# Reordering the Vector engine's statistics chain: mean, variance and edge-fill writes, and the block-1 weight split

A Trainium2 kernel in raw Bass, reviewed for correctness before it was run.

## The reference

~~~python
import numpy as np
import jax
import jax.numpy as jnp
def _softmax(x, axis=-1):
    return jax.nn.softmax(x, axis=axis)
def _gelu(x):
    return jax.nn.gelu(x, approximate=True)
def _silu(x):
    return jax.nn.silu(x)
def _sigmoid(x):
    return jax.nn.sigmoid(x)
def _layernorm(x, axis=-1, eps=1e-5):
    m = jnp.mean(x, axis=axis, keepdims=True)
    v = jnp.var(x, axis=axis, keepdims=True)
    return (x - m) / jnp.sqrt(v + eps)
def _scatter_add(tgt, idx, src, axis=0):
    return tgt.at[idx].add(src)
def _segment_sum(src, seg, n):
    return jax.ops.segment_sum(src, seg, n)
kernel_name = 'mk_conv_preact_d2_conv_nchw32_6c2059'
def setup_inputs(seed: int = 0):
    np.random.seed(seed)
    _w = jnp.asarray
    def _rec_inputs():
        import jax
        import jax.numpy as jnp
        _gk = jax.random.key(seed)
        x = -0.0002928 + 1 * jax.random.normal(jax.random.fold_in(_gk, 1), (8, 32, 128, 128), jnp.float32)
        return x
    x = _rec_inputs()
    def _L0_conv_setup():
        import jax, jax.numpy as jnp
        import numpy as np
        key = jax.random.key(seed)
        k1, k2, k3 = jax.random.split(key, 3)
        x = jax.random.normal(k1, (8, 32, 128, 128), dtype=jnp.float32)
        weight = jax.random.normal(k2, (32, 32, 3, 3), dtype=jnp.float32)
        bias = jax.random.normal(k3, (32,), dtype=jnp.float32)
        return {'x': x, 'weight': weight, 'bias': bias, 'stride': 1, 'padding': 1}
    _L0_conv_all = _L0_conv_setup()
    _L0_conv_in = {k: v for k, v in _L0_conv_all.items() if k in ('weight', 'bias', )}
    del _L0_conv_all
    def _L1_conv_setup():
        import jax, jax.numpy as jnp
        import numpy as np
        B, C_IN, H, W = (16, 32, 256, 256)
        C_OUT, KH, KW = (32, 3, 3)
        STRIDE = (1, 1)
        PADDING = (1, 1)
        key = jax.random.key(seed)
        kx, kw = jax.random.split(key)
        x = jax.random.normal(kx, (B, C_IN, H, W), dtype=jnp.float32)
        fan_in = C_IN * KH * KW
        bound = float(np.sqrt(6.0 / fan_in))
        weight = jax.random.uniform(kw, (C_OUT, C_IN, KH, KW), dtype=jnp.float32, minval=-bound, maxval=bound)
        bias = jnp.zeros((C_OUT,), dtype=jnp.float32)
        return {'x': x, 'weight': weight, 'bias': bias}
    _L1_conv_all = _L1_conv_setup()
    _L1_conv_in = {k: v for k, v in _L1_conv_all.items() if k in ('weight', 'bias', )}
    del _L1_conv_all
    return {
        "x": x,
        "L0_conv_weight": _L0_conv_in["weight"],
        "L0_conv_bias": _L0_conv_in["bias"],
        "L1_conv_weight": _L1_conv_in["weight"],
        "L1_conv_bias": _L1_conv_in["bias"],
    }
def reference(x, L0_conv_weight, L0_conv_bias, L1_conv_weight, L1_conv_bias):
    import jax
    import jax.numpy as jnp
    def _L0_conv_ref(x, weight, bias, stride, padding):
        import jax, jax.numpy as jnp
        import numpy as np
        B, C, H, W = x.shape
        O, _, K, _ = weight.shape
        fft_H = 2 ** int(np.ceil(np.log2(H + K - 1)))
        fft_W = 2 ** int(np.ceil(np.log2(W + K - 1)))
        px = jnp.pad(x, ((0, 0), (0, 0), (0, fft_H - H), (0, fft_W - W)))
        fx = jnp.fft.fft2(px, norm='ortho')
        pw = jnp.pad(weight, ((0, 0), (0, 0), (0, fft_H - K), (0, fft_W - K)))
        wf = jnp.fft.fft2(pw, norm='ortho')
        fout = jnp.einsum('bihw,oihw->bohw', fx, wf)
        sp = jnp.fft.ifft2(fout, norm='ortho').real
        out_h = (H + 2 * padding - K) // stride + 1
        out_w = (W + 2 * padding - K) // stride + 1
        sh = (fft_H - out_h) // 2
        sw = (fft_W - out_w) // 2
        out = sp[:, :, sh:sh + out_h, sw:sw + out_w]
        return out + bias[None, :, None, None]
    def _L1_conv_ref(x, weight, bias):
        import jax, jax.numpy as jnp
        import numpy as np
        B, C_IN, H, W = (16, 32, 256, 256)
        C_OUT, KH, KW = (32, 3, 3)
        STRIDE = (1, 1)
        PADDING = (1, 1)
        out = jax.lax.conv_general_dilated(x, weight, window_strides=STRIDE, padding=[(PADDING[0], PADDING[0]), (PADDING[1], PADDING[1])], dimension_numbers=('NCHW', 'OIHW', 'NCHW'))
        return out + bias[None, :, None, None]
    def _gn(v, G=16, eps=1e-5):
        B_, C_, H_, W_ = v.shape
        g = v.reshape(B_, G, C_ // G, H_, W_)
        m = jnp.mean(g, axis=(2, 3, 4), keepdims=True)
        s = jnp.var(g, axis=(2, 3, 4), keepdims=True)
        return ((g - m) / jnp.sqrt(s + eps)).reshape(v.shape)
    def _ln_c(v, eps=1e-6):
        m = jnp.mean(v, axis=1, keepdims=True)
        s = jnp.var(v, axis=1, keepdims=True)
        return (v - m) / jnp.sqrt(s + eps)
    def _ln_t(v, eps=1e-5):
        m = jnp.mean(v, axis=-1, keepdims=True)
        s = jnp.var(v, axis=-1, keepdims=True)
        return (v - m) / jnp.sqrt(s + eps)
    def _to_tokens(v):
        B_, C_, H_, W_ = v.shape
        return v.reshape(B_, C_, H_ * W_).transpose(0, 2, 1)
    def _from_tokens(t, like):
        B_, C_, H_, W_ = like.shape
        return t.transpose(0, 2, 1).reshape(B_, C_, H_, W_)
    x = x + _L0_conv_ref(_gn(x), L0_conv_weight, L0_conv_bias, 1, 1)
    x = x + _L1_conv_ref(_gn(x), L1_conv_weight, L1_conv_bias)
    return x
_drawn_inputs = setup_inputs
def setup_inputs(seed=0):
    import zlib
    import numpy as np
    out = dict(_drawn_inputs(seed))
    spreads = {'L1_conv_bias': (0.0, 0.1)}
    factors = {}
    for name, (base, spread) in spreads.items():
        noise = np.random.default_rng([zlib.crc32(name.encode()), seed]).standard_normal(out[name].shape)
        drawn = base * np.exp(spread * noise) if base else spread * noise
        out[name] = jnp.asarray(drawn.astype(out[name].dtype))
    for name, factor in factors.items():
        out[name] = (out[name] * factor).astype(out[name].dtype)
    return out
~~~

## The kernel before

This version passed the check below.

~~~python
from contextlib import ExitStack
import concourse.bass as bass
from concourse import mybir
F32 = mybir.dt.float32
F32R = mybir.dt.float32r
ALU = mybir.AluOpType
ACT = mybir.ActivationFunctionType
P = 128
SIDE = 65
CELLS = SIDE * SIDE
OUT = 64
VALID = OUT * OUT
REG = 34
SRC = SIDE - REG
EPS = 1e-5
FFT_SCALE = 1.0 / 256.0
PAD_K = CELLS / VALID
L0_ROWS = [(0, 12), (12, 11), (23, 11)]
L1_ROWS = 8
CH1 = OUT // L1_ROWS
HD_ROWS = [(0, 9)] + [(9 + 8 * k, 8) for k in range(7)]
PIECES = [(0, 12), (12, 34), (34, 48), (48, SIDE)]
STATS = [(0, 12, 0, REG, 0), (12, 11, 0, REG, 1), (23, 11, 0, REG, 1),
         (0, 12, REG, SIDE - REG, 0), (12, 11, REG, SIDE - REG, 1), (23, 11, REG, SIDE - REG, 1),
         (34, 7, 0, SIDE, 2), (41, 7, 0, SIDE, 2), (48, 6, 0, SIDE, 3), (54, 6, 0, SIDE, 3), (60, 5, 0, SIDE, 3)]
ORDER = sorted(range(len(STATS)), key=lambda k: STATS[k][4])
N0 = len(L0_ROWS)
EARLY = 5
EARLY2 = 6
FIRST_AT = 1
ROOT_AT = 6
SUMS_AT = 4
CONSTS0, CONSTS1 = 4, 2
WARM = (32, 12, 14, 16)
PRODUCTS = ("hh", "hl", "lh")
def conv_blocks(nc, x, w0, w1, ident, g, bias0, bias1, out):
    images = x.shape[0]
    with ExitStack() as ctx:
        def sb(name, shape, dt=F32):
            return ctx.enter_context(nc.sbuf_tensor(name, shape, dt))
        def ps(name, shape):
            return ctx.enter_context(nc.psum_tensor(name, shape, F32))
        def sem(name):
            return ctx.enter_context(nc.semaphore(name))
        xs = [sb(f"x_{p}", [P, SIDE, SIDE]) for p in range(2)]
        hi1 = [sb(f"hi1_{p}", [P, SIDE, SIDE], F32R) for p in range(2)]
        lo1 = [sb(f"lo1_{p}", [P, SIDE, SIDE], F32R) for p in range(2)]
        hl0 = sb("hl0", [P, 2, REG + 1, REG + 1], F32R)
        w0_base, w1_base = sb("w0_base", [P, 512]), sb("w1_base", [P, 512])
        identity = sb("identity", [P, 512])
        w_scaled = sb("w_scaled", [P, 512])
        w0_hi, w0_lo = sb("w0_hi", [P, 512], F32R), sb("w0_lo", [P, 512], F32R)
        w1_hi = [sb(f"w1_hi_{p}", [P, 512], F32R) for p in range(2)]
        w1_lo = [sb(f"w1_lo_{p}", [P, 512], F32R) for p in range(2)]
        group = sb("group", [P, P])
        b0, b1 = sb("b0", [P, 1]), sb("b1", [P, 1])
        b0_2, b0_sq = sb("b0_2", [P, 1]), sb("b0_sq", [P, 1])
        bn = [sb(f"bn_{p}", [P, len(STATS), 6]) for p in range(2)]
        mv = sb("mv", [P, 2])
        mom = sb("mom", [P, 4])
        tmp = sb("tmp", [P, 8])
        neg_mean0 = sb("neg_mean0", [P, 1])
        neg_mean1 = [sb(f"neg_mean1_{p}", [P, 1]) for p in range(2)]
        out_bias = [sb(f"out_bias_{p}", [P, 1]) for p in range(2)]
        var, std, rstd = sb("var", [P, 2]), sb("std", [P, 2]), sb("rstd", [P, 2])
        zeros = sb("zeros", [P, 512], mybir.dt.bfloat16)
        stage = sb("stage", [P, CH1 // 2, 2 * 512])
        ps1 = ps("ps1", [P, 4, 512])
        ps0 = ps("ps0", [P, N0, 512])
        psg = ps("psg", [P, 4])
        consts0_in, consts1_in = sem("consts0_in"), sem("consts1_in")
        zeros_ready = sem("zeros_ready")
        x_in = [[sem(f"x_in_{p}_{q}") for q in range(len(PIECES))] for p in range(2)]
        dve_done = sem("dve_done")
        moments, sums = sem("moments"), sem("sums")
        var_ready, std_ready = sem("var_ready"), sem("std_ready")
        mean1 = sem("mean1")
        hi0_ready, operands0, w1_ready = sem("hi0_ready"), sem("operands0"), sem("w1_ready")
        conv0 = sem("conv0")
        hd1_ready, lo1_ready = sem("hd1_ready"), sem("lo1_ready")
        conv1, evicted = sem("conv1"), sem("evicted")
        stored = [sem(f"stored_{k}") for k in range(CH1 // 2)]
        block = ctx.enter_context(nc.Block())
        loops = (images - 2) // 2
        def sums_at(j, par):
            return SUMS_AT + int(isinstance(j, int) and 2 * j + par == 0)
        @block.sync
        def _(sp):
            def load(j, par, behind=False, pieces=range(len(PIECES))):
                for q in pieces:
                    r0, r1 = PIECES[q]
                    if behind:
                        split = 1 + min(k for k, (first, rows) in enumerate(HD_ROWS) if first + rows >= r1)
                        sp.wait_ge(lo1_ready, CH1 * (2 * j + par - 2) + split)
                    sp.dma_start(xs[par][:, r0:r1, :].rearrange("p y x -> p (y x)"),
                                 x[2 * j + par, :, r0 * SIDE:r1 * SIDE]).then_inc(x_in[par][q], 16)
            def store(j, par, k, c0, c1):
                sp.wait_ge(evicted, CH1 * (2 * j + par) + 2 * k + c1)
                sp.dma_start(out[2 * j + par, :, (2 * k + c0) * 512:(2 * k + c1) * 512],
                             stage[:, k, c0 * 512:c1 * 512]).then_inc(stored[k], 16)
            load(0, 0)
            for dst, src in ((group, g), (b0, bias0), (b1, bias1), (w0_base, w0)):
                sp.dma_start(dst[:], src).then_inc(consts0_in, 16)
            load(0, 1)
            for dst, src in ((w1_base, w1), (identity, ident)):
                sp.dma_start(dst[:], src).then_inc(consts1_in, 16)
            load(1, 0, behind=True)
            def step(j, par, ahead, last=False):
                for k in range(CH1 // 2 - 1):
                    store(j, par, k, 0, 2)
                if ahead:
                    load(j + 1 + par, 1 - par, behind=True, pieces=[0])
                if last:
                    store(j, par, CH1 // 2 - 1, 0, 1)
                    store(j, par, CH1 // 2 - 1, 1, 2)
                else:
                    store(j, par, CH1 // 2 - 1, 0, 2)
                if ahead:
                    load(j + 1 + par, 1 - par, behind=True, pieces=range(1, len(PIECES)))
            with sp.Fori(0, loops - 1) as j:
                step(j, 0, True)
                step(j, 1, True)
            step(loops - 1, 0, True)
            step(loops - 1, 1, False)
            step(loops, 0, False)
            step(loops, 1, False, last=True)
            for k in range(CH1 // 2):
                sp.wait_ge(stored[k], 16 * (images + int(k == CH1 // 2 - 1)))
        @block.vector
        def _(dve):
            SETUP, SOURCE, SUMMED, CHAIN = 3, 4, 9, 10
            CHAIN_OF = {(True, True): CHAIN, (True, False): CHAIN - 1, (False, True): CHAIN - 2}
            count = {"base": 0, "n": 0}
            def begin(base):
                count.update(base=base, n=0)
            def done(ins):
                count["n"] += 1
                ins.then_inc(dve_done, 1)
            def settle():
                dve.wait_ge(dve_done, count["base"] + count["n"])
            def end(steps):
                assert count["n"] == steps, (count, steps)
            def aggregate(par):
                settle()
                nc.vector.memset(tmp[:, 0:1], 0.0)
                done(nc.vector.bn_aggr(mv[:], bn[par][:].rearrange("p k s -> p (k s)")))
                settle()
            def source_stats(j, par, which):
                X = xs[par]
                seen = -1
                for k in which:
                    r0, rows, c0, cols, piece = STATS[k]
                    if piece > seen:
                        dve.wait_ge(x_in[par][piece], 16 * (j + 1))
                        seen = piece
                    stats = nc.vector.bn_stats(bn[par][:, k, :], X[:, r0:r0 + rows, c0:c0 + cols])
                return stats
            def source_moments(j, par, base, which=ORDER):
                begin(base)
                done(source_stats(j, par, which))
                aggregate(par)
                done(nc.vector.tensor_scalar(mom[:, 0:1], mv[:, 0:1], PAD_K, None, ALU.mult))
                done(nc.vector.scalar_tensor_tensor(tmp[:, 0:1], mv[:, 0:1], mv[:, 0:1], mv[:, 1:2], ALU.mult, ALU.add))
                settle()
                nc.vector.tensor_scalar(mom[:, 2:3], tmp[:, 0:1], PAD_K, None, ALU.mult).then_inc(moments, 1)
                end(SOURCE)
            def summed_moments(j, par, base, last=False):
                begin(base)
                n = 2 * j + par
                X = xs[par]
                for k, (r0, rows) in enumerate(L0_ROWS):
                    dve.wait_ge(conv0, N0 * n + k + 1)
                    area = X[:, r0:r0 + rows, 0:REG]
                    done(nc.vector.tensor_tensor(area, area, ps0[:, k, 0:rows * REG].rearrange("p (y x) -> p y x", x=REG),
                                                 ALU.add))
                settle()
                nc.vector.memset(X[0:64, 0:1, 0:REG], 0.0)
                nc.vector.memset(X[0:32, 1:REG, 0:1], 0.0)
                done(nc.vector.memset(X[64:96, 0:REG, 0:1], 0.0))
                settle()
                for k, (r0, rows) in enumerate(L0_ROWS):
                    stats = nc.vector.bn_stats(bn[par][:, k, :], X[:, r0:r0 + rows, 0:REG])
                done(stats)
                aggregate(par)
                done(nc.vector.tensor_scalar(mom[:, 1:2], mv[:, 0:1], PAD_K, b0[:, 0:1], ALU.mult, ALU.add))
                done(nc.vector.scalar_tensor_tensor(tmp[:, 0:1], mv[:, 0:1], mv[:, 0:1], mv[:, 1:2], ALU.mult, ALU.add))
                settle()
                done(nc.vector.tensor_scalar(tmp[:, 1:2], mom[:, 1:2], b0_2[:, 0:1], b0_sq[:, 0:1], ALU.mult,
                                             ALU.subtract))
                settle()
                square = nc.vector.scalar_tensor_tensor(mom[:, 3:4], tmp[:, 0:1], PAD_K, tmp[:, 1:2], ALU.mult, ALU.add)
                if last:
                    square.then_inc(moments, 1)
                end(SUMMED)
            def chain(s, one, zero, base):
                begin(base)
                if one:
                    j1, par = one
                    n1 = 2 * j1 + par
                if zero:
                    j0, par0 = zero
                    n0 = 2 * j0 + par0
                dve.wait_ge(sums, s + 1)
                if zero:
                    nc.vector.tensor_scalar(neg_mean0[:], psg[:, 0:1], -1.0, None, ALU.mult)
                if one:
                    wait_before(evicted, CH1, j1, par)
                    nc.vector.tensor_tensor(neg_mean1[par][:], b0[:], psg[:, 1:2], ALU.subtract)
                    nc.vector.tensor_tensor(out_bias[par][:], b1[:], psg[:, 1:2], ALU.add)
                done(nc.vector.tensor_copy(tmp[:, 0:2], psg[:, 0:2]))
                settle()
                done(nc.vector.tensor_tensor(tmp[:, 2:4], tmp[:, 0:2], tmp[:, 0:2], ALU.mult))
                settle()
                done(nc.vector.tensor_tensor(tmp[:, 4:6], psg[:, 2:4], tmp[:, 2:4], ALU.subtract))
                settle()
                nc.vector.tensor_scalar(var[:], tmp[:, 4:6], 0.0, EPS, ALU.max, ALU.add).then_inc(var_ready, 1)
                if one:
                    X = xs[par]
                    for p0, p1, edge in ((0, 64, X[0:64, 0, :]), (64, 128, X[64:128, SIDE - 1, :]),
                                         (0, 32, X[0:32, 1:SIDE, 0]), (64, 96, X[64:96, 0:SIDE - 1, 0]),
                                         (32, 64, X[32:64, 1:SIDE, SIDE - 1]), (96, 128, X[96:128, 0:SIDE - 1, SIDE - 1])):
                        mean = neg_mean1[par][p0:p1, 0:1].broadcast_to([p1 - p0, edge.shape[1]])
                        fill = nc.vector.tensor_scalar(edge, mean, -1.0, None, ALU.mult)
                    fill.then_inc(mean1, 1)
                dve.wait_ge(std_ready, s + 1)
                r = tmp[:, 0:2]
                done(nc.vector.reciprocal(r, std[:]))
                settle()
                done(nc.vector.scalar_tensor_tensor(tmp[:, 2:4], r, -0.5, r, ALU.mult, ALU.mult))
                settle()
                done(nc.vector.tensor_tensor(tmp[:, 4:6], tmp[:, 2:4], var[:], ALU.mult))
                settle()
                done(nc.vector.scalar_tensor_tensor(rstd[:], tmp[:, 4:6], 1.5, r, ALU.add, ALU.mult))
                settle()
                def operands_of_block0():
                    X = xs[par0]
                    z = hl0[:].bitcast(F32)
                    def zero_padding(part):
                        nc.vector.memset(z[64:128, part, REG - 1:REG, 0:REG], 0.0)
                        nc.vector.memset(z[32:64, part, 0:REG, REG - 1:REG], 0.0)
                        return nc.vector.memset(z[96:128, part, 0:REG - 1, REG - 1:REG], 0.0)
                    done(nc.vector.tensor_scalar(w0_hi[:], w0_base[:], rstd[:, 0:1], None, ALU.mult))
                    dve.wait_ge(hi0_ready, n0 + 1)
                    zero_padding(0).then_inc(operands0, 1)
                    settle()
                    nc.vector.scalar_tensor_tensor(w0_lo[:], w0_base[:], rstd[:, 0:1], w0_hi[:].bitcast(F32), ALU.mult,
                                                   ALU.subtract).then_inc(operands0, 1)
                    dve.wait_ge(operands0, 3 * n0 + 1)
                    done(nc.vector.scalar_tensor_tensor(hl0[:, 1, 0:REG, 0:REG], X[:, SRC:SIDE, SRC:SIDE],
                                                        neg_mean0[:, 0:1], hl0[:, 0, 0:REG, 0:REG].bitcast(F32), ALU.add,
                                                        ALU.subtract))
                    settle()
                    zero_padding(1).then_inc(operands0, 1)
                def weights_of_block1():
                    done(nc.vector.scalar_tensor_tensor(w_scaled[:], w1_base[:], rstd[:, 1:2], identity[:], ALU.mult,
                                                        ALU.add))
                    settle()
                    wait_before(conv1, CH1, j1, par)
                    nc.vector.tensor_copy(w1_hi[par][:], w_scaled[:]).then_inc(w1_ready, 1)
                    dve.wait_ge(w1_ready, 2 * n1 + 1)
                    nc.vector.tensor_tensor(w1_lo[par][:], w_scaled[:], w1_hi[par][:].bitcast(F32),
                                            ALU.subtract).then_inc(w1_ready, 1)
                if zero:
                    operands_of_block0()
                if one:
                    weights_of_block1()
                end(CHAIN_OF[bool(zero), bool(one)])
            def wait_before(s, per, j, par):
                if not (isinstance(j, int) and j == 0):
                    dve.wait_ge(s, per * (2 * j + par - 1))
            nc.vector.memset(zeros[:], 0.0).then_inc(zeros_ready, 1)
            nc.vector.memset(hl0[:].bitcast(F32), 0.0)
            nc.vector.memset(mom[:], 0.0)
            source_moments(0, 0, 0)
            begin(SOURCE)
            dve.wait_ge(consts0_in, CONSTS0 * 16)
            done(nc.vector.tensor_scalar(w0_base[:], w0_base[:], FFT_SCALE, None, ALU.mult))
            done(nc.vector.tensor_scalar(b0_2[:], b0[:], 2.0, None, ALU.mult))
            done(nc.vector.tensor_tensor(b0_sq[:], b0[:], b0[:], ALU.mult))
            settle()
            at = SOURCE + SETUP
            chain(0, None, (0, 0), at)
            at += CHAIN_OF[True, False]
            source_stats(0, 1, ORDER[:EARLY])
            summed_moments(0, 0, at, last=True)
            at += SUMMED
            dve.wait_ge(consts1_in, CONSTS1 * 16)
            chain(1, (0, 0), None, at)
            at += CHAIN_OF[False, True]
            source_moments(0, 1, at, ORDER[EARLY:])
            at += SOURCE
            chain(2, None, (0, 1), at)
            source_stats(1, 0, ORDER[:EARLY2])
            first = at + CHAIN_OF[True, False]
            def step(j, par, two):
                n = 2 * j + par
                at = first + (SUMMED + SOURCE + CHAIN) * n
                summed_moments(j + par, 1 - par, at, last=not two)
                if two:
                    started = EARLY2 if isinstance(n, int) and n == 0 else 0
                    source_moments(j + 1, par, at + SUMMED, ORDER[started:])
                chain(n + 3, (j + par, 1 - par), (j + 1, par) if two else None, at + SUMMED + (SOURCE if two else 0))
            step(0, 0, True)
            with dve.Fori(0, loops - 1) as j:
                step(j, 1, True)
                step(j + 1, 0, True)
            step(loops - 1, 1, True)
            step(loops, 0, False)
        @block.scalar
        def _(act):
            def root(s):
                act.wait_ge(var_ready, s + 1)
                nc.scalar.activation(std[:], var[:], ACT.Sqrt).then_inc(std_ready, 1)
            def high0(j, par):
                nc.scalar.activation(hl0[:, 0, 0:REG, 0:REG], xs[par][:, SRC:SIDE, SRC:SIDE], ACT.Identity,
                                     bias=neg_mean0[:, 0:1]).then_inc(hi0_ready, 1)
            def high1(j, par, k):
                n = 2 * j + par
                if k == 0:
                    act.wait_ge(mean1, n + 1)
                    if not (isinstance(j, int) and j == 0):
                        act.wait_ge(conv1, CH1 * (n - 1))
                r0, rows = HD_ROWS[k]
                src = xs[par][:, r0:r0 + rows, :]
                nc.scalar.activation(hi1[par][:, r0:r0 + rows, :], src, ACT.Identity, bias=neg_mean1[par][:, 0:1])
                nc.scalar.activation(src, src, ACT.Identity, bias=neg_mean1[par][:, 0:1]).then_inc(hd1_ready, 1)
            def evict(j, par, k):
                n = 2 * j + par
                act.wait_ge(conv1, CH1 * n + k + 1)
                if k % 2 == 0 and not (isinstance(n, int) and n == 0):
                    act.wait_ge(stored[k // 2], 16 * n)
                nc.scalar.activation(stage[:, k // 2, 512 * (k % 2):512 * (k % 2) + 512], ps1[:, k % 4, :], ACT.Identity,
                                     bias=out_bias[par][:, 0:1]).then_inc(evicted, 1)
            root(0)
            high0(0, 0)
            root(1)
            for k in range(CH1):
                if k == ROOT_AT:
                    root(2)
                    high0(0, 1)
                high1(0, 0, k)
            def step(j, par, one, two):
                at = sums_at(j, par)
                for k in range(CH1):
                    evict(j, par, k)
                    if k == at and one:
                        root(2 * j + par + 3)
                    if k >= at and one:
                        for part in range(CH1 * (k - at) // (CH1 - at), CH1 * (k + 1 - at) // (CH1 - at)):
                            high1(j + par, 1 - par, part)
                            if part == 0 and two:
                                high0(j + 1, par)
            step(0, 0, True, True)
            with act.Fori(0, loops - 1) as j:
                step(j, 1, True, True)
                step(j + 1, 0, True, True)
            step(loops - 1, 1, True, True)
            step(loops, 0, True, False)
            step(loops, 1, False, False)
        @block.gpsimd
        def _(pool):
            def low1(j, par):
                n = 2 * j + par
                for k, (r0, rows) in enumerate(HD_ROWS):
                    pool.wait_ge(hd1_ready, CH1 * n + k + 1)
                    if k == 0 and not (isinstance(j, int) and j == 0):
                        pool.wait_ge(conv1, CH1 * (n - 1))
                    part = slice(r0, r0 + rows)
                    nc.gpsimd.tensor_tensor(lo1[par][:, part, :], xs[par][:, part, :],
                                            hi1[par][:, part, :].bitcast(F32), ALU.subtract).then_inc(lo1_ready, 1)
            low1(0, 0)
            low1(0, 1)
            with pool.Fori(1, images // 2) as j:
                low1(j, 0)
                low1(j, 1)
        @block.tensor
        def _(pe):
            def group_sums(s):
                pe.wait_ge(moments, s + 1)
                nc.tensor.matmul(psg[:], group[:], mom[:], start=True, stop=True).then_inc(sums, 1)
            def block0(n):
                for hl in PRODUCTS:
                    pe.wait_ge(operands0, 3 * n + {"hh": 1, "hl": 2, "lh": 3}[hl])
                    for k, (r0, rows) in enumerate(L0_ROWS):
                        acc = ps0[:, k, 0:rows * REG].rearrange("p (y x) -> p y x", x=REG)
                        for s in range(4):
                            w = (w0_lo if hl == "hl" else w0_hi)[:, s * P:(s + 1) * P]
                            y, c = r0 + s // 2, s % 2
                            d = hl0[:, int(hl == "lh"), y:y + rows, c:c + REG]
                            mm = nc.tensor.matmul(acc, w, d, start=(hl == "hh" and s == 0), stop=(hl == "lh" and s == 3))
                        if hl == "lh":
                            mm.then_inc(conv0, 1)
            def block1(j, par, k):
                n = 2 * j + par
                if not (isinstance(n, int) and n == 0 and k < 4):
                    pe.wait_ge(evicted, CH1 * n + k - 3)
                for hl in PRODUCTS:
                    if hl == "hh":
                        pe.wait_ge(hd1_ready, CH1 * n + k + 1)
                    if hl == "lh":
                        pe.wait_ge(lo1_ready, CH1 * n + k + 1)
                    elif k == 0:
                        pe.wait_ge(w1_ready, 2 * n + {"hh": 1, "hl": 2}[hl])
                    for s in range(4):
                        w = (w1_lo if hl == "hl" else w1_hi)[par][:, s * P:(s + 1) * P]
                        y, c = k * L1_ROWS + s // 2, s % 2
                        d = (lo1 if hl == "lh" else hi1)[par][:, y:y + L1_ROWS, c:c + OUT]
                        mm = nc.tensor.matmul(ps1[:, k % 4, :], w, d, start=(hl == "hh" and s == 0),
                                              stop=(hl == "lh" and s == 3))
                mm.then_inc(conv1, 1)
            def keep_warm(products):
                for _ in range(products):
                    nc.tensor.matmul(ps1[:, 3, :], zeros[:, 0:P], zeros[:], start=True, stop=True)
            pe.wait_ge(zeros_ready, 1)
            keep_warm(WARM[0])
            pe.wait_ge(consts0_in, CONSTS0 * 16)
            group_sums(0)
            keep_warm(WARM[1])
            block0(0)
            keep_warm(WARM[2])
            group_sums(1)
            keep_warm(WARM[3])
            def step(j, par, one, two):
                n = 2 * j + par
                for k in range(CH1):
                    block1(j, par, k)
                    if k == FIRST_AT and isinstance(n, int) and n == 0:
                        group_sums(2)
                    if k == FIRST_AT + 1 and isinstance(n, int) and n == 0:
                        block0(1)
                    if k == sums_at(j, par) and one:
                        group_sums(n + 3)
                if two:
                    block0(n + 2)
            step(0, 0, True, True)
            with pe.Fori(0, loops - 1) as j:
                step(j, 1, True, True)
                step(j + 1, 0, True, True)
            step(loops - 1, 1, True, True)
            step(loops, 0, True, False)
            step(loops, 1, False, False)
def kernel(x, L0_conv_weight, L0_conv_bias, L1_conv_weight, L1_conv_bias):
    import numpy as np
    import concourse.bacc as bacc
    from concourse.bass_utils import run_bass_kernel_spmd
    x = np.asarray(x)
    B, C, H, W = x.shape
    padded = np.zeros((B, C, H + 2, W + 2), x.dtype)
    padded[:, :, 1:-1, 1:-1] = x
    cells = padded.reshape(B, C, SIDE, 2, SIDE, 2).transpose(0, 3, 5, 1, 2, 4)
    def toeplitz(weight, tap):
        weight = np.asarray(weight)
        big = np.zeros((2, 2, C, 2, 2, 2, 2, C), weight.dtype)
        for a, b, sy, sx, c, d in np.ndindex(2, 2, 2, 2, 2, 2):
            kh, kw = tap(sy, a, c), tap(sx, b, d)
            if 0 <= kh < 3 and 0 <= kw < 3:
                big[a, b, :, sy, sx, c, d, :] = weight[:, :, kh, kw].T
        return big.reshape(P, 4 * P)
    def tap1(s, a, c):
        return 2 * s + a - c
    def tap0(s, a, c):
        return 2 + c - 2 * s - a
    centre = np.zeros((C, C, 3, 3), np.float32)
    centre[np.arange(C), np.arange(C), 1, 1] = 1.0
    channel = np.arange(P) % C
    same_group = (channel[:, None] // 2 == channel[None, :] // 2).astype(np.float32)
    arrays = {
        "x": np.ascontiguousarray(cells).reshape(B, P, CELLS),
        "w0": toeplitz(L0_conv_weight, tap0),
        "w1": toeplitz(L1_conv_weight, tap1),
        "ident": toeplitz(centre, tap1),
        "g": same_group / np.float32(8),
        "bias0": np.tile(np.asarray(L0_conv_bias), 4).reshape(P, 1),
        "bias1": np.tile(np.asarray(L1_conv_bias), 4).reshape(P, 1),
    }
    nc = bacc.Bacc("TRN2", target_bir_lowering=False, num_devices=1)
    args = [nc.dram_tensor(name, a.shape, F32, kind="ExternalInput").ap() for name, a in arrays.items()]
    out = nc.dram_tensor("out", (B, P, VALID), F32, kind="ExternalOutput").ap()
    conv_blocks(nc, *args, out)
    r = run_bass_kernel_spmd(nc, [arrays], core_ids=[0])
    got = r.results[0]["out"].reshape(B, 2, 2, C, OUT, OUT)
    return got.transpose(0, 3, 4, 1, 5, 2).reshape(B, C, H, W)
~~~

## The change

The change shortens the path from the group sums to the variance, so that ScalarE can start its square root sooner. `neg_mean0` and `out_bias` move behind the `var` write. The six edge fills move into a helper `pad`, and two of them now fill the gaps between dependent chain steps. The high half of the block-1 weights is computed directly into `w1_hi` by a fused multiply-add, so TensorE gets it before `w_scaled` is written, and the step counts are adjusted to match.

~~~diff
--- before.py
+++ after.py
@@ -127,10 +127,10 @@
             for k in range(CH1 // 2):
                 sp.wait_ge(stored[k], 16 * (images + int(k == CH1 // 2 - 1)))
         @block.vector
         def _(dve):
-            SETUP, SOURCE, SUMMED, CHAIN = 3, 4, 9, 10
-            CHAIN_OF = {(True, True): CHAIN, (True, False): CHAIN - 1, (False, True): CHAIN - 2}
+            SETUP, SOURCE, SUMMED, CHAIN = 3, 4, 9, 11
+            CHAIN_OF = {(True, True): CHAIN, (True, False): CHAIN - 2, (False, True): CHAIN - 2}
             count = {"base": 0, "n": 0}
             def begin(base):
                 count.update(base=base, n=0)
             def done(ins):
@@ -191,8 +191,17 @@
                 square = nc.vector.scalar_tensor_tensor(mom[:, 3:4], tmp[:, 0:1], PAD_K, tmp[:, 1:2], ALU.mult, ALU.add)
                 if last:
                     square.then_inc(moments, 1)
                 end(SUMMED)
+            def pad(par, first, end):
+                X = xs[par]
+                edges = ((0, 64, X[0:64, 0, :]), (64, 128, X[64:128, SIDE - 1, :]),
+                         (0, 32, X[0:32, 1:SIDE, 0]), (64, 96, X[64:96, 0:SIDE - 1, 0]),
+                         (32, 64, X[32:64, 1:SIDE, SIDE - 1]), (96, 128, X[96:128, 0:SIDE - 1, SIDE - 1]))
+                for p0, p1, edge in edges[first:end]:
+                    mean = neg_mean1[par][p0:p1, 0:1].broadcast_to([p1 - p0, edge.shape[1]])
+                    fill = nc.vector.tensor_scalar(edge, mean, -1.0, None, ALU.mult)
+                return fill
             def chain(s, one, zero, base):
                 begin(base)
                 if one:
                     j1, par = one
@@ -200,29 +209,27 @@
                 if zero:
                     j0, par0 = zero
                     n0 = 2 * j0 + par0
                 dve.wait_ge(sums, s + 1)
+                if one:
+                    wait_before(evicted, CH1, j1, par)
+                    done(nc.vector.tensor_tensor(neg_mean1[par][:], b0[:], psg[:, 1:2], ALU.subtract))
+                done(nc.vector.tensor_copy(tmp[:, 0:2], psg[:, 0:2]))
+                settle()
+                done(nc.vector.tensor_tensor(tmp[:, 2:4], tmp[:, 0:2], tmp[:, 0:2], ALU.mult))
+                if one:
+                    pad(par, 0, 1)
+                settle()
+                done(nc.vector.tensor_tensor(tmp[:, 4:6], psg[:, 2:4], tmp[:, 2:4], ALU.subtract))
+                if one:
+                    pad(par, 1, 2)
+                settle()
+                nc.vector.tensor_scalar(var[:], tmp[:, 4:6], 0.0, EPS, ALU.max, ALU.add).then_inc(var_ready, 1)
                 if zero:
                     nc.vector.tensor_scalar(neg_mean0[:], psg[:, 0:1], -1.0, None, ALU.mult)
                 if one:
-                    wait_before(evicted, CH1, j1, par)
-                    nc.vector.tensor_tensor(neg_mean1[par][:], b0[:], psg[:, 1:2], ALU.subtract)
                     nc.vector.tensor_tensor(out_bias[par][:], b1[:], psg[:, 1:2], ALU.add)
-                done(nc.vector.tensor_copy(tmp[:, 0:2], psg[:, 0:2]))
-                settle()
-                done(nc.vector.tensor_tensor(tmp[:, 2:4], tmp[:, 0:2], tmp[:, 0:2], ALU.mult))
-                settle()
-                done(nc.vector.tensor_tensor(tmp[:, 4:6], psg[:, 2:4], tmp[:, 2:4], ALU.subtract))
-                settle()
-                nc.vector.tensor_scalar(var[:], tmp[:, 4:6], 0.0, EPS, ALU.max, ALU.add).then_inc(var_ready, 1)
-                if one:
-                    X = xs[par]
-                    for p0, p1, edge in ((0, 64, X[0:64, 0, :]), (64, 128, X[64:128, SIDE - 1, :]),
-                                         (0, 32, X[0:32, 1:SIDE, 0]), (64, 96, X[64:96, 0:SIDE - 1, 0]),
-                                         (32, 64, X[32:64, 1:SIDE, SIDE - 1]), (96, 128, X[96:128, 0:SIDE - 1, SIDE - 1])):
-                        mean = neg_mean1[par][p0:p1, 0:1].broadcast_to([p1 - p0, edge.shape[1]])
-                        fill = nc.vector.tensor_scalar(edge, mean, -1.0, None, ALU.mult)
-                    fill.then_inc(mean1, 1)
+                    pad(par, 2, 6).then_inc(mean1, 1)
                 dve.wait_ge(std_ready, s + 1)
                 r = tmp[:, 0:2]
                 done(nc.vector.reciprocal(r, std[:]))
                 settle()
@@ -251,13 +258,14 @@
                                                         ALU.subtract))
                     settle()
                     zero_padding(1).then_inc(operands0, 1)
                 def weights_of_block1():
+                    wait_before(conv1, CH1, j1, par)
+                    nc.vector.scalar_tensor_tensor(w1_hi[par][:], w1_base[:], rstd[:, 1:2], identity[:], ALU.mult,
+                                                   ALU.add).then_inc(w1_ready, 1)
                     done(nc.vector.scalar_tensor_tensor(w_scaled[:], w1_base[:], rstd[:, 1:2], identity[:], ALU.mult,
                                                         ALU.add))
                     settle()
-                    wait_before(conv1, CH1, j1, par)
-                    nc.vector.tensor_copy(w1_hi[par][:], w_scaled[:]).then_inc(w1_ready, 1)
                     dve.wait_ge(w1_ready, 2 * n1 + 1)
                     nc.vector.tensor_tensor(w1_lo[par][:], w_scaled[:], w1_hi[par][:].bitcast(F32),
                                             ALU.subtract).then_inc(w1_ready, 1)
                 if zero:
~~~

## The check

The check is the build for the chip, then a run in the instruction-level simulator with its race detector on. The run must end, and the outputs must be finite and agree with the reference within bounds. The ways it can end:

A. it passes
B. a data race: two accesses to the same memory (SBUF, PSUM or DRAM) that nothing orders, a PSUM bank conflict among them
C. a semaphore race: a wait that different increments can meet, or an increment or clear that is not ordered with a wait and can change what the wait sees
D. deadlock or hang: instructions wait on each other for ever, whether the build finds the cycle, the simulator stops, or the run times out
E. NaN or inf turns up in an output or on the way
F. wrong values: finite, but they differ from the reference by more than the check allows
G. a read of memory that was never written or still holds another tile's data, or an access out of bounds
H. the build refuses the kernel: no space, an operand or instruction that the hardware rules do not allow, or a check of the builder such as low-precision accumulation
I. the chip stops the program with an error

## The review, before the run

**`neg_mean0` (least trusted).** VectorE writes it in `chain`. ScalarE reads it as the bias in `high0`, and VectorE reads it for `hl0` part 1.

Before the change the write came ahead of the `tensor_copy` and of the `var` instruction that carries `.then_inc(var_ready, 1)`. ScalarE's `act.wait_ge(var_ready, s + 1)` in `root` therefore covered it. Now the write is issued after that instruction, so `var_ready` says nothing about it. The write carries no increment of its own.

- **Chains with `one` and `zero`.** In ScalarE's `step`, `high0(j + 1, par)` follows `high1(..., 0)`, which waits on `mean1 >= n + 1`. `pad(par, 2, 6).then_inc(mean1, 1)` follows the `neg_mean0` write, so the order holds.
- **`chain(0, None, (0, 0))`.** There is no `mean1` increment. ScalarE runs `root(0)` and then `high0(0, 0)`, and its only wait is `var_ready >= 1`. The next VectorE wait, `std_ready >= 1`, orders ScalarE before VectorE, which is the wrong direction. Nothing orders the write before the bias read.
- **`chain(2, None, (0, 1))`.** The same hole exists at `k == ROOT_AT`: `root(2); high0(0, 1)`. The `mean1 >= 1` met at `k == 0` came from chain 1, before this write.

In time the small VectorE write probably lands while ScalarE is still doing the square root, so the values may well be right. A detector that follows semaphore order should still report the pair. If ScalarE did win in chain 0, it would read unwritten bytes.

**Counts on `dve_done`.**
- Both branches: `neg_mean1`, copy, square, subtract, four rstd steps, `w0_hi`, `hl0` low and `w_scaled` make 11 = `CHAIN`.
- Zero only: 7 + 2 = 9 = `CHAIN - 2`.
- One only: 1 + 7 + 1 = 9 = `CHAIN - 2`.
- `SUMMED` stays 9 and `SOURCE` stays 4, so the loop stride is 24 per step. The asserts in `end` hold and every `settle` target is right.

**`neg_mean1` and `pad`.** The `neg_mean1` write is now a counted step. The `settle` after the copy covers it before `pad(par, 0, 1)` reads it. ScalarE waits for `mean1`, which comes after all six fills. Reuse is still held by `wait_before(evicted, ...)`. Safe.

**Edges of `xs`.** The early fills write rows 0 and 64. The statistics reads finished and were settled in `summed_moments`. The `high0` reads of that image completed before `hi0_ready`, which an earlier chain waited on. The six regions are disjoint. Safe.

**`psg`.** `neg_mean0` and `out_bias` now read it after `var`. The next `group_sums` waits on `moments`, which a later VectorE instruction increments. Safe.

**`out_bias`.** ScalarE's `evict` waits on `conv1`, which depends on `w1_ready`, and that comes later in VectorE order. The `evicted` wait protects the overwrite. Safe.

**`w1_hi`, `w_scaled`, `w1_lo`.** `wait_before(conv1, ...)` now precedes the direct write to `w1_hi`. `rstd` is settled. `w1_lo` waits for both `settle()` and `w1_ready >= 2 * n1 + 1`. There are still two increments per image, matching TensorE's waits. The same fused operation feeds `w1_hi` and `w_scaled`, so the split keeps its accuracy. An F32R output from this instruction is already used for `w0_lo`. Safe.

**Deadlock.** The `evicted` wait still precedes `var_ready`, as before, and no new cross-engine wait appears. The parameters `first` and `end` of `pad` only shadow names locally.

**Shapes and build.** The edge slices and broadcasts are unchanged. Nothing new is allocated.

Chances: A 9%, B 84%, C 2%, D 1%, E 1%, F 1%, G 1%, H 1%, I 0%.
Forecast: B.

## The result

The version failed with a data race.

~~~text
RaceCondition: Single-core race (core 0)
READ(neg_mean0) without proper synchronization with prior op WRITE(neg_mean0) which is DVE instruction #27, but this READ is only synchronized with DVE instructions through #26.
Prior Instruction I-322 : DVE TensorScalarPtr out=[dt.float32@neg_mean0_set:[[1, 128], [1, 1]]] in=[dt.float32@psg_set:[[4, 128], [1, 1]], -1] op0=AluOpType.mult reverse0=False op1=AluOpType.bypass reverse1=False apply_transpose=False is_tensor_scalar_addr=False is_scalar_tensor_tensor=False is_tensor_tensor_scan=False negate_second_output=False 
Current Instruction I-1034 : ACT Activation out=[dt.float32r@hl0_set:[[2450, 128], [35, 34], [1, 34]]] in=[dt.float32@x_0_set+2046:[[4225, 128], [65, 34], [1, 34]], dt.float32@neg_mean0_set:[[1, 128], [1, 1]], 1, 0] func=ActivationFunctionType.Identity  update:S[hi0_ready]++1
~~~

## The repair

A later version passed the same check. Against the failing version:

~~~diff
--- before.py
+++ after.py
@@ -214,18 +214,18 @@
                     wait_before(evicted, CH1, j1, par)
                     done(nc.vector.tensor_tensor(neg_mean1[par][:], b0[:], psg[:, 1:2], ALU.subtract))
                 done(nc.vector.tensor_copy(tmp[:, 0:2], psg[:, 0:2]))
-                settle()
-                done(nc.vector.tensor_tensor(tmp[:, 2:4], tmp[:, 0:2], tmp[:, 0:2], ALU.mult))
-                if one:
-                    pad(par, 0, 1)
-                settle()
-                done(nc.vector.tensor_tensor(tmp[:, 4:6], psg[:, 2:4], tmp[:, 2:4], ALU.subtract))
-                if one:
-                    pad(par, 1, 2)
-                settle()
-                nc.vector.tensor_scalar(var[:], tmp[:, 4:6], 0.0, EPS, ALU.max, ALU.add).then_inc(var_ready, 1)
                 if zero:
                     nc.vector.tensor_scalar(neg_mean0[:], psg[:, 0:1], -1.0, None, ALU.mult)
+                settle()
+                done(nc.vector.tensor_tensor(tmp[:, 2:4], tmp[:, 0:2], tmp[:, 0:2], ALU.mult))
+                if one:
+                    pad(par, 0, 1)
+                settle()
+                done(nc.vector.tensor_tensor(tmp[:, 4:6], psg[:, 2:4], tmp[:, 2:4], ALU.subtract))
+                if one:
+                    pad(par, 1, 2)
+                settle()
+                nc.vector.tensor_scalar(var[:], tmp[:, 4:6], 0.0, EPS, ALU.max, ALU.add).then_inc(var_ready, 1)
                 if one:
                     nc.vector.tensor_tensor(out_bias[par][:], b1[:], psg[:, 1:2], ALU.add)
                     pad(par, 2, 6).then_inc(mean1, 1)
~~~

## Which parts matter

Each of these was run through the same check:

- only the part of the repair at lines 217 to 217 (from `settle()`) of the failing version: failed with a data race, as before
- only the part of the repair at lines 227 to 228 (from `if zero:`) of the failing version: read memory that it had not written, or went out of bounds ("RuntimeError: Attempt to read data for sbuf tensor neg_mean0 (id: 33) accessed memory that's uninitialized")

## Why

The fault is where `neg_mean0` is written relative to the instruction that signals ScalarE. In the failing `chain`, these lines stand in this order:

`nc.vector.tensor_scalar(var[:], tmp[:, 4:6], 0.0, EPS, ALU.max, ALU.add).then_inc(var_ready, 1)`
`nc.vector.tensor_scalar(neg_mean0[:], psg[:, 0:1], -1.0, None, ALU.mult)`

The second line carries no increment. ScalarE starts with `root(0)` and then `high0(0, 0)`. Its only wait there is `act.wait_ge(var_ready, s + 1)`, which vouches for VectorE up to the `var` instruction and no further. `high0` then reads `neg_mean0[:, 0:1]` as its bias.

The tool's numbers fit a count of VectorE instructions with waits left out:
- Three memsets are #1 to #3.
- In `source_moments(0, 0, 0)`, the eleven `bn_stats` are #4 to #14. The `tmp` memset, `bn_aggr`, two `mom`/`tmp` operations and the last `mom` write are #15 to #19.
- The three setup operations on `w0_base`, `b0_2` and `b0_sq` are #20 to #22.
- In `chain(0, None, (0, 0), at)`, the copy, square and subtract are #23 to #25, `var` is #26 and `neg_mean0` is #27.

That is the message exactly: a write by "DVE instruction #27" and a read "only synchronized with DVE instructions through #26". The reader takes `x_0_set` and updates `hi0_ready`, which is `high0(0, 0)`. The tool calls the write the prior operation, so the write came first in this run. The complaint is about order, not about a wrong value.

The repair puts the `if zero:` write back ahead of `var`, directly after the `tensor_copy`. `neg_mean0` then precedes the instruction that increments `var_ready`, so the existing ScalarE wait covers it. This is a cure: the wait now really does order the read after the write. The printed diff removes and re-adds the square, the subtract, the two early `pad` calls and the `var` line, but leaves them unchanged. The real content is one move.

The partial runs agree, if the part at line 217 is read as the insertion before that `settle()` and the part at lines 227 to 228 as the deletion. With the insertion alone, the late write remains after `var` and the race remains. With the deletion alone, `neg_mean0` is never written, and the run stops on an uninitialized read of it. Both halves are needed.

The rest of the change has nothing to do with the failure: the moved `out_bias`, the split edge fills, the fused `w1_hi` write and the new step counts. All of it stays in the version that passed.

By the code, `chain(2, None, (0, 1), at)` with `high0(0, 1)` has the same hole. The chains that handle both blocks are covered by `mean1`, which is incremented after the `neg_mean0` write. Only one report is printed, so the chain 2 hole is not shown separately. The full report of the insertion-only run is not printed either, so its exact pair of instructions is not shown.

## On a chip

The code leaves a real ordering gap on a chip too: if ScalarE won, `high0(0, 0)` would use unwritten bytes as its bias, and `high0(0, 1)` would use the previous image's mean. VectorE issues the small write right after `var` while ScalarE must first run the `Sqrt`, and the Trainium skill's page "ScalarE: Activation LUTs" gives an activation a fixed cost of about 186 ns or more, but lets back-to-back activations overlap by about 93 ns. The write may therefore often win, but no chip run is shown, and whatever margin there is comes from timing, not order.

## The review in hindsight

The review forecast B and named the buffer, the writer, the reader and the first chain that fails. The deciding step was "Now the write is issued after that instruction, so `var_ready` says nothing about it." It came from asking which increment the reader's wait depends on, and where the moved write now stands relative to that increment.

It then separated the chains. It cleared those with both blocks through `mean1` and left `chain(0, None, (0, 0))` and `chain(2, None, (0, 1))` exposed. The tool's report is the first of these; the second was not reported separately.

It also judged that the values "may well be right" and that the detector would still object. That fits the report, which lists the write as the prior operation. Its remark that losing the race in chain 0 would read unwritten bytes fits the deletion-only run, where `neg_mean0`, with that write gone, is indeed read uninitialized. Its step counts of 11, 9 and 9 were not contradicted: the repaired version keeps them and passes. No real flaw shows.

## What to carry to other kernels

When an instruction without its own increment is moved later, find every other engine that reads its output and the increment that reader waits on. If the write has moved past that increment, the wait no longer covers it, even if the write wins in time. Check each combination of optional branches separately, since a later signal such as `mean1` may cover the steady loop but be absent in the first, partial calls.
